# A change to a kernel

A Trainium2 kernel in raw Bass. Each change is traced through the code before it is run; then its result is given, and at the end why.

## The inputs

From the reference program:

~~~python
kernel_name = 'mk_seq_preln_d1_jaxref_r4_aff5db'
_drawn_inputs = setup_inputs
def setup_inputs(seed: int=0):
    np.random.seed(seed)
    _w = jnp.asarray
    def _L0_attn_setup():
        import jax, jax.numpy as jnp
        import numpy as np
        WINDOW = 16
        B, S, E, H = (2, 512, 256, 16)
        HD = E // H
        def _blocked_mask(seq_len: int) -> jnp.ndarray:
            i = jnp.arange(seq_len)[:, None]
            j = jnp.arange(seq_len)[None, :]
            return (j <= i) & (j >= i - WINDOW)
        key = jax.random.key(seed)
        k1, k2, k3, k4, k5, k6 = jax.random.split(key, 6)
        input_embeddings = jax.random.normal(k1, (B, S, E), dtype=jnp.float32)
        token_ids = jax.random.randint(k2, (B, S), 0, 8000, dtype=jnp.int64)
        in_proj_weight = jax.random.normal(k3, (3 * E, E), dtype=jnp.float32) * 0.02
        in_proj_bias = jax.random.normal(k4, (3 * E,), dtype=jnp.float32) * 0.02
        out_proj_weight = jax.random.normal(k5, (E, E), dtype=jnp.float32) * 0.02
        out_proj_bias = jax.random.normal(k6, (E,), dtype=jnp.float32) * 0.02
        return {'input_embeddings': input_embeddings, 'token_ids': token_ids, 'in_proj_weight': in_proj_weight, 'in_proj_bias': in_proj_bias, 'out_proj_weight': out_proj_weight, 'out_proj_bias': out_proj_bias}
    _L0_attn_in = _L0_attn_setup()
    def _L0_ffn_setup():
        import jax, jax.numpy as jnp
        import numpy as np
        D_MODEL = 256
        key = jax.random.key(seed)
        k_x, k_w, k_a1, k_a2 = jax.random.split(key, 4)
        x = jax.random.normal(k_x, (4, 512, D_MODEL), dtype=jnp.float32)
        weight = jax.random.normal(k_w, (D_MODEL, D_MODEL), dtype=jnp.float32) * 0.02
        aux_weight1 = jax.random.normal(k_a1, (D_MODEL, D_MODEL), dtype=jnp.float32) * 0.02
        aux_weight2 = jax.random.normal(k_a2, (D_MODEL, D_MODEL), dtype=jnp.float32) * 0.02
        bias = jnp.zeros((D_MODEL,), dtype=jnp.float32)
        return {'x': x, 'weight': weight, 'aux_weight1': aux_weight1, 'aux_weight2': aux_weight2, 'bias': bias}
    _L0_ffn_in = _L0_ffn_setup()
    _d = {'L0_attn_input_embeddings': _L0_attn_in['input_embeddings'], 'L0_attn_token_ids': _L0_attn_in['token_ids'], 'L0_attn_in_proj_weight': _L0_attn_in['in_proj_weight'], 'L0_attn_in_proj_bias': _L0_attn_in['in_proj_bias'], 'L0_attn_out_proj_weight': _L0_attn_in['out_proj_weight'], 'L0_attn_out_proj_bias': _L0_attn_in['out_proj_bias'], 'L0_ffn_weight': _L0_ffn_in['weight'], 'L0_ffn_aux_weight1': _L0_ffn_in['aux_weight1'], 'L0_ffn_aux_weight2': _L0_ffn_in['aux_weight2'], 'L0_ffn_bias': _L0_ffn_in['bias']}
    _x0 = _d['L0_attn_input_embeddings']
    _d['L0_attn_input_embeddings'] = jax.random.normal(jax.random.fold_in(jax.random.key(seed), 1), (4, 2048, 256), dtype=_x0.dtype)
    del _x0
    return _d
def setup_inputs(seed=0):
    import zlib
    import numpy as np
    out = dict(_drawn_inputs(seed))
    spreads = {'L0_ffn_bias': (0.0, 2.0)}
    factors = {'L0_attn_in_proj_weight': 8.0,
     'L0_attn_in_proj_bias': 8.0,
     'L0_attn_out_proj_weight': 8.0,
     'L0_attn_out_proj_bias': 12.593,
     'L0_ffn_weight': 8.0,
     'L0_ffn_aux_weight1': 8.0,
     'L0_ffn_aux_weight2': 8.0}
    for name, (base, spread) in spreads.items():
        noise = np.random.default_rng([zlib.crc32(name.encode()), seed]).standard_normal(out[name].shape)
        drawn = base * np.exp(spread * noise) if base else spread * noise
        out[name] = jnp.asarray(drawn.astype(out[name].dtype))
    for name, factor in factors.items():
        out[name] = (out[name] * factor).astype(out[name].dtype)
    return out
~~~

## The kernel

This version passes the check below. Parts that the changes do not touch are left out, as marked.

~~~python
from collections import namedtuple
from contextlib import ExitStack
from itertools import count
import concourse.bass as bass
from concourse import mybir
F32 = mybir.dt.float32
BF16 = mybir.dt.bfloat16
F16 = mybir.dt.float16
I32 = mybir.dt.int32
ALU = mybir.AluOpType
ACT = mybir.ActivationFunctionType
AX = mybir.AxisListType
P = 128
BATCH, SEQ, EMB, HEADS = 4, 2048, 256, 16
HD = EMB // HEADS
WINDOW = 16
EPS = 1e-5
CHUNK = 512
CPB = SEQ // CHUNK
NCH = BATCH * CPB
TPC = CHUNK // P
HALVES = EMB // P
KBS = SEQ // P
HG = 4
# ... lines 25 to 33 left out
FAST_ROWS = FAST_DOT + 1
HALF_P = P // 2
PASS_HEADS = HEADS // HALVES
QUADS = PASS_HEADS // 2
KEYS = HALF_P
KBLOCKS = SEQ // KEYS
KPC = CHUNK // KEYS
V_COLS = HD + 1
V_ROW = HALVES * HG * V_COLS
# ... lines 43 to 75 left out
NORM2_LIMIT = 3600.0
BOUND2_LIMIT = 57600.0
BAND = P + WINDOW
FAST_BAND = KEYS + WINDOW
LEAST_SUM = 1e-26
# ... lines 81 to 100 left out
        def sem(name):
            return ctx.enter_context(nc.semaphore(name))
        keep = {
            "ident": sb("ident", [P, P]),
            "w_qkv": sb("w_qkv", [P, HALVES, 3 * EMB]),
            "w_o": sb("w_o", [P, HALVES, EMB]),
            "w_ffn": sb("w_ffn", [P, HALVES, EMB]),
            "bias_qk": sb("bias_qk", [P, 2 * HALVES]),
# ... lines 109 to 116 left out
            "worst": sb("worst", [HEADS, 3, BATCH]),
# ... lines 118 to 135 left out
def load_queries(sp, lay, step, hg, q_parts):
    b, qc = divmod(step, CPB)
    for e in range(2):
        for r in range(len(FAST_Q)):
            rows = slice(e * HALF_P + r * HD, e * HALF_P + (r + 1) * HD)
# ... lines 141 to 143 left out
def load_keys(sp, lay, b, hg, cc, k_parts, scored=None, at=0, parities=(0, 1)):
    tokens = slice(cc * CHUNK, (cc + 1) * CHUNK)
    for e in parities:
        for r in range(len(FAST_K)):
# ... lines 148 to 150 left out
            rows = slice(e * HALF_P + r * HD, e * HALF_P + (r + 1) * HD)
# ... lines 152 to 160 left out
def first_batch(nc, keep, lay, x, w_qkv_t, b_qk, b_v_sides, q_parts, k_parts, guard_keys):
    with ExitStack() as ctx:
# ... lines 163 to 166 left out
        def sem(name):
            return ctx.enter_context(nc.semaphore(name))
        ident, w_qkv, bias_qk, head_of = keep["ident"], keep["w_qkv"], keep["bias_qk"], keep["head_of"]
# ... lines 170 to 220 left out
        worst_done = sem("worst_done")
# ... lines 222 to 262 left out
        def _(pool):
# ... lines 264 to 274 left out
            def set_ones(buffer, done):
                columns = lay["vs"][buffer][:, 0:KBLOCKS * V_ROW].rearrange("p (n d) -> p n d", d=V_COLS)
# ... lines 277 to 301 left out
            for side in range(2):
# ... lines 303 to 305 left out
                pool.wait_ge(consts, 9 + 2 * side)
                pool.affine_select(out=half, in_=half, compare_op=ALU.is_ge, fill=1.0, base=WINDOW,
                                   pattern=[[-1, FAST_BAND]], channel_multiplier=1).then_inc(consts, 1)
                pool.wait_ge(consts, 10 + 2 * side)
            pool.wait_ge(max_done, 2)
            pool.tensor_tensor(product[:], qk_max[:, 0:1], qk_max[:, 1:2], ALU.mult).then_inc(pool_step, 1)
            pool.wait_ge(pool_step, next(pool_steps))
            pool.tensor_copy(keep["worst"][:, 0:2, 0], qk_max[:]).then_inc(worst_done, 1)
            pool.tensor_copy(keep["worst"][:, 2:3, 0], product[:]).then_inc(worst_done, 1)
            pool.wait_ge(cleared, 7)
            pool.tensor_tensor(bound[:], product[:], keep["half_power"][:], ALU.pow).then_inc(pool_step, 1)
            pool.wait_ge(pool_step, next(pool_steps))
# ... lines 318 to 320 left out
        def _(dve):
# ... lines 322 to 364 left out
            def take_v(c):
# ... lines 366 to 368 left out
                for k in range(KPC // 4):
                    dve.wait_ge(v_ready, (c - LATE) * 2 + k + 1)
                    at = (c * KPC + k * 4) * V_ROW
                    dve.tensor_tensor(
                        vs[:, at:at + 4 * V_ROW].rearrange("p (k n d) -> p k n d", k=4, d=V_COLS)[:, :, :, 0:HD],
                        ps_v[:, k * 4:k * 4 + 4].rearrange("p k (n d) -> p k n d", d=HD),
                        keep["bias_v"][:].rearrange("p (n d) -> p n d", d=HD).unsqueeze(1).to_broadcast(
                            [P, 4, HALVES * HG, HD]), ALU.add).then_inc(v_copied, 1)
            def take_norms(c):
                dve.wait_ge(norms_ready, c + 1)
                dve.tensor_reduce(qk_sq[:, c:c + 1], ps_norm[0:HALF_P], AX.X, ALU.max).then_inc(norms_copied, 1)
# ... lines 380 to 398 left out
        def _(act):
            act.wait_ge(bias_qk_in, 16)
            act.activation(bias_qk[:, 0:HALVES], bias_qk[:, 0:HALVES], ACT.Copy, scale=HD ** -0.5).then_inc(q_bias_scaled, 1)
# ... lines 402 to 499 left out
def stream(nc, keep, lay, x, w_o_t, b_o, b_f, w1_t, a1_t, a2, q_parts, k_parts, row_inverse, out):
    with ExitStack() as ctx:
# ... lines 502 to 505 left out
        def sem(name):
            return ctx.enter_context(nc.semaphore(name))
        ident, w_qkv, bias_qk, head_of = keep["ident"], keep["w_qkv"], keep["bias_qk"], keep["head_of"]
        qs, ks = lay["qs"], lay["ks"]
        probs = sb("probs", [P, RING, HG, CHUNK])
        raw = sb("raw", [P, 2, CHUNK])
        ctx_in = sb("ctx_in", [P, HALVES, CHUNK])
        inverse = sb("inverse", [P, HALVES, CHUNK])
        sums = sb("sums", [P, 64])
        sums_floor = sb("sums_floor", [P, 64])
        sums_inv = sb("sums_inv", [P, 64])
        sums_fine = sb("sums_fine", [P, 64])
# ... lines 518 to 530 left out
        d_square = sb("d_square", [P, 2, EMB])
# ... lines 532 to 547 left out
        fine = sb("s_fine", [P, 1])
        bad = sb("s_bad", [P, 1])
        any_bad = sb("s_any_bad", [P, 1])
        over = sb("s_over", [HEADS, 3, BATCH])
        over_any = sb("s_over_any", [HEADS, 1])
        scores = bank("scores", [P, HG, CHUNK])
        outs = bank("outs", [P, 2, CHUNK])
        spare = [bank("spare0", [P, CHUNK]), bank("spare1", [P, CHUNK])]
        dve_step = sem("dve_step")
        dve_steps = count(1)
# ... lines 558 to 562 left out
        summed = sem("summed")
        out_free = sem("out_free")
        ctx_moved = sem("ctx_moved")
        sums_in = sem("sums_in")
        inverted = sem("inverted")
        checked = sem("checked")
# ... lines 569 to 571 left out
        ctx_scaled = sem("ctx_scaled")
# ... lines 573 to 587 left out
        norms_copied = sem("s_norms_copied")
        max_done = sem("s_max_done")
        worst_done = sem("s_worst_done")
        shift_done = sem("s_shift_done")
# ... lines 592 to 601 stand in the diff
        y_ready = sem("s_y_ready")
        x2_done = sem("s_x2_done")
        f_stats_step = sem("s_f_stats_step")
        f_stats_done = sem("s_f_stats_done")
# ... lines 606 to 610 left out
        pre_done = sem("s_pre_done")
        under_done = sem("under_done")
        under_inverted = sem("under_inverted")
        squash_done = sem("s_squash_done")
# ... lines 615 to 622 stand in the diff
        PROJECTED = NCH - CPB
        def unit(u):
            step, r = divmod(u, STEP)
            b, qc = divmod(step, CPB)
            hg, i = divmod(r, KBLOCKS)
# ... lines 628 to 631 left out
        MASKS_PER_BATCH = HALVES * sum(
            masked_columns(qc, kb) is not None for qc in range(CPB) for kb in range(KBLOCKS))
        MASKS_BEFORE = [masks_before(u) for u in range(NCH * STEP + 1)]
        def weighed_at(position):
            return position - LAG if 0 <= position - LAG < NCH * STEP else None
# ... lines 637 to 642 left out
                    found.append((c, at, c + 1 < PROJECTED))
            return found
        block = ctx.enter_context(nc.Block())
        @block.sync
# ... lines 647 to 653 stand in the diff
                    first = (hg * PASS_HEADS + side * HG) * 8
                    sp.dma_start(sums[first:first + HG * 8], raw[HD:P:32, side]).then_inc(sums_in, 16)
            def move_context(step, hg):
                move_sums(step, hg)
                if step:
                    sp.wait_ge(y_ready, step * 2)
                for side in range(2):
                    for c in range(HG):
                        rows = slice((side * HG + c) * HD, (side * HG + c + 1) * HD)
                        sp.dma_start(ctx_in[rows, hg], raw[32 * c:32 * c + HD, side]).then_inc(ctx_moved, 16)
            def spread_inverse(step, hg):
                n = step * HALVES + hg
                sp.wait_ge(inverted, n + 1)
                heads = row_inverse[hg * PASS_HEADS:(hg + 1) * PASS_HEADS]
                if step:
                    sp.wait_ge(inverse_in, (n - 1) * 16)
                sp.dma_start(heads.rearrange("h (k t) -> (h k) t", t=HALF_P), sums_inv[hg * HALF_P:(hg + 1) * HALF_P]
                             ).then_inc(inverse_out, 16)
                sp.wait_ge(inverse_out, (n + 1) * 16)
                if step:
                    sp.wait_ge(ctx_scaled, n - 1)
                sp.dma_start(inverse[:, hg], heads.unsqueeze(1).to_broadcast([PASS_HEADS, HD, CHUNK])
                             ).then_inc(inverse_in, 16)
# ... lines 677 to 741 left out
            for dst, src in ((a1t, a1_t), (a2s, a2), (w1t, w1_t)):
# ... lines 743 to 745 left out
                sp.dma_start(dst[:], src.partition_broadcast(P)).then_inc(rest_in, 16)
            for step in range(NCH):
                run_step(step)
            start_chunk(NCH - 1, NCH * STEP - TPC)
# ... lines 750 to 756 stand in the diff
            sp.wait_ge(stored, NCH * TPC * 16)
        @block.gpsimd
        def _(pool):
            bias = keep["bias_o"][:].unsqueeze(1).to_broadcast([P, TPC, EMB])
            def rsqrt(step):
                pool.wait_ge(stats_done, step + 1)
                pool.tensor_tensor(var_eps[:], mean_var[:, :, 1], keep["eps"][:], ALU.add).then_inc(pool_step, 1)
                pool.wait_ge(pool_step, next(pool_steps))
# ... lines 765 to 775 left out
            def f_rsqrt(c):
                pool.wait_ge(f_stats_done, c + 1)
                pool.tensor_tensor(f_var_eps[:], f_mean_var[:, :, 1], keep["eps"][:], ALU.add).then_inc(pool_step, 1)
                pool.wait_ge(pool_step, next(pool_steps))
                pool.tensor_tensor(f_rstd[:], f_var_eps[:], keep["minus_half"][:], ALU.pow).then_inc(f_rstd_done, 1)
            def guard_of(b):
                pool.wait_ge(max_done, 2 * b + 2)
                pool.tensor_tensor(product[:], qk_max[:, 0:1], qk_max[:, 1:2], ALU.mult).then_inc(pool_step, 1)
                pool.wait_ge(pool_step, next(pool_steps))
                pool.tensor_copy(keep["worst"][:, 0:2, b + 1], qk_max[:]).then_inc(worst_done, 1)
                pool.tensor_copy(keep["worst"][:, 2:3, b + 1], product[:]).then_inc(worst_done, 1)
                pool.tensor_tensor(bound[:], product[:], keep["half_power"][:], ALU.pow).then_inc(pool_step, 1)
                pool.wait_ge(pool_step, next(pool_steps))
# ... lines 789 to 792 left out
            def finished(op):
                op.then_inc(pool_step, 1)
                pool.wait_ge(pool_step, next(pool_steps))
# ... lines 796 to 816 left out
            for step in range(NCH):
# ... lines 818 to 830 left out
                    f_rsqrt(step - 1)
                if projects:
                    square(step, 2)
                    square(step, 3)
                    if step % CPB == CPB - 1:
                        guard_of(step // CPB)
            add_bias(NCH - 1)
            pool.wait_ge(fine_ready, 3)
            pool.partition_all_reduce(any_bad[:], bad[:], P, bass.bass_isa.ReduceOp.max).then_inc(all_bad, 1)
            for t in range(TPC):
                column = slice(t, t + 1)
                pool.wait_ge(f_stats_done, TAIL + t + 1)
                pool.tensor_tensor(f_var_eps[:, column], f_mean_var[:, t, 1:2], keep["eps"][:, column], ALU.add
                                   ).then_inc(pool_step, 1)
                pool.wait_ge(pool_step, next(pool_steps))
                pool.tensor_tensor(f_rstd[:, column], f_var_eps[:, column], keep["minus_half"][:, column], ALU.pow
                                   ).then_inc(f_rstd_done, 1)
        @block.vector
        def _(dve):
            def mask(u):
# ... lines 851 to 854 left out
                keep_row = keep["allowed"][:, at:at + cols].unsqueeze(1).to_broadcast([P, HG, cols])
                dve.tensor_tensor(tiles, tiles, keep_row, ALU.mult).then_inc(masked, 1)
            def evacuate(step, hg):
                n = step * HALVES + hg
                dve.wait_ge(summed, (n + 1) * KBLOCKS)
                if n:
                    dve.wait_ge(ctx_moved, n * 128)
                    dve.wait_ge(sums_in, n * 32)
                dve.tensor_copy(raw[:, 0], outs[:, 0])
                dve.tensor_copy(raw[:, 1], outs[:, 1]).then_inc(out_free, 1)
            def invert(c, hg):
                n = c * HALVES + hg
                rows = slice(hg * HALF_P, (hg + 1) * HALF_P)
                dve.wait_ge(sums_in, n * 32 + 32)
                dve.tensor_scalar(sums_floor[rows], sums[rows], SUM_FLOOR, None, ALU.max).then_inc(dve_step, 1)
                dve.wait_ge(checked, n)
                if c == 0:
                    dve.wait_ge(fine_set, 1)
                dve.scalar_tensor_tensor(out=sums_fine[rows], in0=sums[rows], scalar=LEAST_SUM, in1=sums_fine[rows],
                                         op0=ALU.is_ge, op1=ALU.mult).then_inc(checked, 1)
                dve.wait_ge(dve_step, next(dve_steps))
                if c:
                    dve.wait_ge(inverse_out, (n - 1) * 16)
                dve.reciprocal(sums_inv[rows], sums_floor[rows]).then_inc(inverted, 1)
            def scale_context(c, half):
                dve.wait_ge(ctx_moved, (c * HALVES + half + 1) * 128)
                dve.wait_ge(inverse_in, (c * HALVES + half + 1) * 16)
                dve.tensor_tensor(ctx_in[:, half], ctx_in[:, half], inverse[:, half], ALU.mult).then_inc(ctx_scaled, 1)
# ... lines 883 to 907 left out
            def take_qk(step, j):
# ... lines 909 to 914 left out
                dve.tensor_scalar(qk_f[:, j % 2], spare[0][:], scale, bias_qk[:, j:j + 1], ALU.mult, ALU.add
                                  ).then_inc(dve_step, 1)
                dve.wait_ge(dve_step, next(dve_steps))
# ... lines 918 to 927 left out
            def take_v(step, half):
                b, qc = (0, step + LATE) if step < 0 else divmod(step + CPB, CPB)
                dve.wait_ge(v_ready, (step + LATE) * 2 + half + 1)
                if step >= CPB:
                    dve.wait_ge(summed, (b - 1) * CPB * STEP)
                at = (qc * KPC + half * 4) * V_ROW
                columns = lay["vs"][b % 2][:, at:at + 4 * V_ROW].rearrange(
                    "p (k n d) -> p k n d", k=4, d=V_COLS)[:, :, :, 0:HD]
                dve.tensor_tensor(
                    columns, spare[0][:].rearrange("p (k n d) -> p k n d", k=4, d=HD),
                    keep["bias_v"][:].rearrange("p (n d) -> p n d", d=HD).unsqueeze(1).to_broadcast(
                        [P, 4, HALVES * HG, HD]), ALU.add).then_inc(dve_step, 1)
                dve.wait_ge(dve_step, next(dve_steps))
                dve.tensor_tensor(columns, columns, spare[1][:].rearrange("p (k n d) -> p k n d", k=4, d=HD),
                                  ALU.add).then_inc(v_copied, 1)
            def take_norms(step):
# ... lines 944 to 948 left out
                dve.tensor_copy(both, spare[0][0:HALF_P]).then_inc(dve_step, 1)
                dve.wait_ge(dve_step, next(dve_steps))
                dve.tensor_tensor(both, both, spare[1][0:HALF_P], ALU.add).then_inc(dve_step, 1)
                dve.wait_ge(dve_step, next(dve_steps))
# ... lines 953 to 955 left out
            def take_maxima(b):
                dve.wait_ge(norms_copied, 2 * CPB * (b + 1))
                if b:
                    dve.wait_ge(worst_done, 2 * b)
                for w in range(2):
                    dve.tensor_reduce(qk_max[:, w:w + 1], qk_sq[:, w], AX.X, ALU.max).then_inc(max_done, 1)
# ... lines 962 to 966 left out
            def add_attention(c, pair):
                dve.wait_ge(biased, c + 1)
                dve.wait_ge(y_ready, c * 2 + pair + 1)
                tiles = x2s[c % 2][:, 2 * pair:2 * pair + 2]
                dve.tensor_tensor(tiles, tiles, spare[0][:].rearrange("p (t e) -> p t e", t=2), ALU.add
                                  ).then_inc(dve_step, 1)
                dve.wait_ge(dve_step, next(dve_steps))
# ... lines 974 to 1003 left out
            def add_f_bias(c, pair):
# ... lines 1005 to 1010 left out
                dve.tensor_tensor(tiles, spare[0][:].rearrange("p (t e) -> p t e", t=2),
                                  keep["bias_f"][:].unsqueeze(1).to_broadcast([P, 2, EMB]), ALU.add).then_inc(dve_step, 1)
                dve.wait_ge(dve_step, next(dve_steps))
                dve.tensor_tensor(tiles, tiles, spare[1][:].rearrange("p (t e) -> p t e", t=2), ALU.add
# ... lines 1015 to 1017 left out
            def invert_under(c, quarter):
                dve.wait_ge(under_done, c + 1)
                columns = quarter_of(t_under, quarter)
                if quarter == 3:
                    dve.reciprocal(columns, columns).then_inc(under_inverted, 1)
                else:
                    dve.reciprocal(columns, columns)
            def settled(op):
# ... lines 1026 to 1037 stand in the diff
                    dve.wait_ge(pre_done, c * 2 + 2)
                    settled(dve.tensor_scalar(at, at, TANH_EDGE, -TANH_EDGE, ALU.min, ALU.max))
                    settled(dve.tensor_tensor(d_square[:], at, at, ALU.mult))
                elif part == 1:
                    settled(dve.tensor_scalar(d_under[:], d_square[:], TANH_UNDER[0], TANH_UNDER[1], ALU.mult, ALU.add))
                    settled(dve.tensor_tensor(d_under[:], d_under[:], d_square[:], ALU.mult))
                elif part == 2:
                    settled(dve.scalar_tensor_tensor(d_under[:], d_under[:], TANH_UNDER[2], d_square[:], ALU.add, ALU.mult))
                    settled(dve.tensor_scalar(d_under[:], d_under[:], TANH_UNDER[3], 1.0, ALU.add, ALU.mult))
                elif part == 3:
                    settled(dve.tensor_scalar(d_over[:], d_square[:], TANH_OVER[0], TANH_OVER[1], ALU.mult, ALU.add))
                    settled(dve.tensor_tensor(d_over[:], d_over[:], d_square[:], ALU.mult))
                elif part == 4:
                    settled(dve.scalar_tensor_tensor(d_over[:], d_over[:], TANH_OVER[2], d_square[:], ALU.add, ALU.mult))
                    settled(dve.scalar_tensor_tensor(d_over[:], d_over[:], TANH_OVER[3], d_square[:], ALU.add, ALU.mult))
                elif part == 5:
                    settled(dve.scalar_tensor_tensor(d_over[:], d_over[:], TANH_OVER[4], d_square[:], ALU.add, ALU.mult))
# ... lines 1055 to 1059 left out
                else:
                    columns = quarter_of(d_under, part - 7)
# ... lines 1062 to 1065 left out
            def run_step(step):
# ... lines 1067 to 1069 left out
                for r in range(STEP):
# ... lines 1071 to 1123 left out
                    for stage in range(2):
                        if step * STEP + r == FOLD_AT[stage][-1] + 1:
                            take_fold(stage)
                    if finishes:
                        if r == LAG + 5:
                            invert(f, 1)
                        if r == 19:
                            scale_context(f, 1)
                        for pair in range(2):
                            if r == Y_AT[pair][-1] + 1:
                                add_attention(f, pair)
                            if r == Y_AT[pair][-1] + 2:
                                f_statistics(f, pair)
                        if r == 34:
# ... lines 1138 to 1163 stand in the diff
                    dve.wait_ge(biased, NCH)
                    dve.wait_ge(f_rstd_done, NCH - 1)
                dve.wait_ge(y_ready, 2 * TAIL + t + 1)
                dve.tensor_tensor(x2[:, t], x2[:, t], scores[:, t, 0:EMB], ALU.add).then_inc(x2_done, 1)
# ... lines 1168 to 1171 left out
            def tail_normalise(t):
                if t == 0:
                    dve.wait_ge(f_turned, NCH - 1)
                dve.wait_ge(f_stats_done, TAIL + t + 1)
                dve.wait_ge(f_rstd_done, TAIL + t + 1)
                dve.tensor_scalar(f_xn[:, t], x2[:, t], f_mean_var[:, t, 0:1], f_rstd[:, t:t + 1],
                                  ALU.subtract, ALU.mult).then_inc(f_xn_done, 1)
            def tail_bias(t):
                if t == 0:
                    dve.wait_ge(stored, (NCH - 1) * TPC * 16)
                dve.wait_ge(f_ready, 2 * TAIL + t + 1)
                dve.tensor_tensor(pre[:, t], scores[:, t, EMB:], keep["bias_f"][:], ALU.add).then_inc(pre_done, 1)
# ... lines 1184 to 1196 stand in the diff
            tail_sum(0)
            tail_bias(2)
            tail_sum(1)
            tail_bias(3)
            tail_sum(2)
            tail_sum(3)
            dve.wait_ge(all_bad, 1)
            dve.tensor_copy(keep["flag"][:], any_bad[0:1]).then_inc(keep["flag_ready"], 1)
        @block.scalar
        def _(act):
# ... lines 1207 to 1209 left out
            for u in range(NCH * STEP):
                step, r = divmod(u, STEP)
                for slot in range(2):
                    act.wait_ge(scored, 2 * u + slot + 1)
                    if slot == 0 and u >= RING:
                        act.wait_ge(summed, u - RING + 1)
# ... lines 1216 to 1219 left out
            def tail_copy(t):
                act.wait_ge(f_turned, TAIL + t + 1)
                if t == 0:
                    act.wait_ge(f_ready, (NCH - 1) * 2)
                act.activation(f_xt[:, :, t * P:(t + 1) * P], spare[t % 2][:, 0:EMB].rearrange("p (k i) -> p k i", k=HALVES),
                               ACT.Copy).then_inc(f_turn_copied, 1)
# ... lines 1226 to 1237 stand in the diff
            tail_squash(0)
            tail_copy(3)
            tail_squash(1)
            tail_squash(2)
            tail_squash(3)
        @block.tensor
        def _(pe):
            def score(u, slot):
# ... lines 1246 to 1250 left out
                for quarter in range(4):
                    side, part = divmod(quarter, 2)
                    group = hg * QUADS + side * 2 + slot
                    cols = slice(quarter * 32, quarter * 32 + 32)
                    keys = slice(kb * KEYS + part * 32, kb * KEYS + part * 32 + 32)
                    for e in range(2):
                        rows = slice(e * HALF_P, e * HALF_P + FAST_ROWS)
# ... lines 1258 to 1260 left out
            def weigh(u):
                b, qc, hg, i, kb = unit(u)
                if i == 0:
                    if u:
                        pe.wait_ge(out_free, u // KBLOCKS)
# ... lines 1266 to 1279 left out
                last.then_inc(summed, 1)
            def turned_tiles(tiles, pair, k):
                for t in (2 * pair, 2 * pair + 1):
                    for c in range(4):
                        for part in range(2):
                            rows = slice(part * HALF_P, part * HALF_P + HALF_P)
                            at = (k * TPC + t) * HALF_P
                            last = pe.matmul(spare[part][32 * c:32 * c + 32, at:at + HALF_P],
                                             tiles[rows, t, k * P + 32 * c:k * P + 32 * c + 32], ident[rows, rows],
                                             start=True, stop=True)
                return last
            def product(at, weights, moving, k):
                for c in range(4):
                    for part in range(2):
                        rows = slice(part * HALF_P, part * HALF_P + HALF_P)
                        last = pe.matmul(spare[part][32 * c:32 * c + 32, at:at + EMB], weights(rows, c), moving[rows],
                                         start=(k == 0), stop=(k == HALVES - 1))
                return last
            def fold_ffn(stage, i):
                half, k = divmod(i, HALVES)
                if i == 0:
                    if stage == 0:
# ... lines 1302 to 1320 stand in the diff
                if i == 3:
                    last.then_inc(turned, 1)
            def project_qk(step, j, i):
                n, k = divmod(i, HALVES)
# ... lines 1325 to 1331 left out
                last = product(n * EMB, lambda rows, c: w_qkv[rows, k, j * P + 32 * c:j * P + 32 * c + 32],
# ... lines 1333 to 1335 left out
            def project_v(step, half, i):
# ... lines 1337 to 1346 left out
                for k in range(HALVES):
                    for c in range(4):
                        side, part_keys = divmod(c, 2)
                        keys = slice(kb * KEYS + part_keys * 32, kb * KEYS + part_keys * 32 + 32)
                        for part in range(2):
                            rows = slice(part * HALF_P, part * HALF_P + HALF_P)
# ... lines 1353 to 1357 left out
            def sum_squares(step):
                pe.wait_ge(squared, step * 4 + 4)
                pe.wait_ge(v_copied, (step + LATE) * 2 + 1)
                for k in range(HALVES):
                    for w in range(2):
                        for part in range(2):
                            rows = slice(part * HALF_P, part * HALF_P + HALF_P)
# ... lines 1365 to 1367 left out
            def project_out(c, pair, i):
                half, k = divmod(i, HALVES)
                t = 2 * pair + half
                if i == 0:
                    if pair:
                        pe.wait_ge(x2_done, c * 2 + 1)
                    else:
                        pe.wait_ge(ctx_scaled, c * HALVES + 2)
# ... lines 1376 to 1383 left out
                if i == 3:
                    last.then_inc(y_ready, 1)
# ... lines 1386 to 1454 left out
            def tail_out(t):
                for k in range(HALVES):
                    last = pe.matmul(scores[:, t, 0:EMB], ctx_in[:, k, t * P:(t + 1) * P], keep["w_o"][:, k],
                                     start=(k == 0), stop=(k == HALVES - 1))
                last.then_inc(y_ready, 1)
            def tail_turn(t):
                pe.wait_ge(f_xn_done, 2 * TAIL + t + 1)
                if t == 0:
                    pe.wait_ge(pre_done, (NCH - 1) * 2)
                if t >= 2:
                    pe.wait_ge(f_turn_copied, 2 * TAIL + t - 1)
                for k in range(HALVES):
                    last = pe.transpose(spare[t % 2][:, k * P:(k + 1) * P], f_xn[:, t, k * P:(k + 1) * P], ident[:])
                last.then_inc(f_turned, 1)
            def tail_project(t):
                pe.wait_ge(f_turn_copied, 2 * TAIL + t + 1)
                pe.wait_ge(x2_done, 2 * TAIL + t + 1)
                for k in range(HALVES):
# ... lines 1473 to 1481 stand in the diff
            tail_project(0)
            tail_turn(2)
            tail_project(1)
            tail_turn(3)
# ... lines 1486 to 1492 left out
def exact_project(nc, sems, passed, banks, keep, x, b_v, q_exact, k_exact, v_ones):
    with ExitStack() as ctx:
        def sb(name, shape, dt=F32):
            return ctx.enter_context(nc.sbuf_tensor(name, shape, dt))
        def sem(name):
            return sems.enter_context(nc.semaphore(name))
        ident, w_qkv, bias_qk = keep["ident"], keep["w_qkv"], keep["bias_qk"]
# ... lines 1500 to 1533 left out
        def project_sync(sp):
            sp.sem_inc(stored, BEGUN)
            sp.dma_start(bias_v[:], b_v.partition_broadcast(P)).then_inc(bias_in, 16)
            with sp.Fori(0, BATCH) as b:
                for cc in range(CPB):
# ... lines 1539 to 1541 left out
                    sp.dma_start(xin[:], x_tiles[bass.ds(c, 1)].rearrange("o p t e -> (o p) t e")).then_inc(x_in, 16)
# ... lines 1543 to 1553 left out
            sp.wait_ge(stored, NCH * STORES + BEGUN)
# ... lines 1555 to 1562 left out
        def project_vector(dve):
            dve.wait_ge(bias_in, 16)
            dve.wait_ge(ones_set, 1)
            with dve.Fori(0, NCH) as c:
# ... lines 1567 to 1589 left out
                for half in range(HALVES):
                    for side in range(2):
# ... lines 1592 to 1594 left out
                        dve.tensor_tensor(
                            vaug[:, half * 2 + side, :, :, 0:HD],
                            ps_v[:, :, at:at + HG * HD].rearrange("p t (h d) -> p t h d", h=HG),
                            bias_v[:, natural:natural + HG * HD].rearrange("p (h d) -> p h d", h=HG).unsqueeze(
                                1).to_broadcast([P, TPC, HG, HD]), ALU.add).then_inc(v_copied, 1)
# ... lines 1600 to 1630 left out
def exact_attend(nc, sems, passed, banks, keep, q_exact, k_exact, row_guards, v_ones, context):
    with ExitStack() as ctx:
        def sb(name, shape, dt=F32):
            return ctx.enter_context(nc.sbuf_tensor(name, shape, dt))
        def sem(name):
            return sems.enter_context(nc.semaphore(name))
# ... lines 1637 to 1646 left out
        sums = sb("g_sums", [P, CHUNK])
        ctx_t = sb("g_ctx", [P, CHUNK])
        scores, outs = banks[:, 0:HG], banks[:, HG]
# ... lines 1650 to 1664 left out
        summed = sem("g_summed")
# ... lines 1666 to 1691 left out
        def attend_sync(sp):
            def body(n, par, g):
                def rows_of(parts_dram, part):
# ... lines 1695 to 1698 left out
                for r in range(len(Q_ROWS)):
                    rows = slice(r * HD, (r + 1) * HD)
                    sp.dma_start(qs[rows], rows_of(q_exact, Q_ROWS[r])).then_inc(loaded, 16)
                    sp.dma_start(ks[rows], rows_of(k_exact, K_ROWS[r])).then_inc(loaded, 16)
                sp.dma_start(vs[:].rearrange("p k h n -> p (k h n)"),
                             v_ones[bass.ds(n, 1), par].rearrange("o p k n -> (o p) (k n)")).then_inc(loaded, 16)
# ... lines 1705 to 1723 left out
            sp.wait_ge(ctx_out, 2 * PAIRS * CPB * HG * 16)
        def attend_tensor(pe):
            def body(n, par, g):
# ... lines 1727 to 1740 left out
                pe.transpose(outs[0:ROWS, 0:P], row_max[:], keep["ident"][:]).then_inc(turned, 1)
                pe.wait_ge(guard_in, g * 16 + 16)
                for u in range(UNITS):
# ... lines 1744 to 1760 left out
                    last.then_inc(summed, 1)
# ... lines 1762 to 1771 left out
            dve.tensor_copy(ident_bf[:], keep["ident"][:]).then_inc(consts, 1)
# ... lines 1773 to 1810 left out
def exact_finish(nc, sems, passed, banks, keep, x, context, out):
    with ExitStack() as ctx:
        def sb(name, shape, dt=F32):
            return ctx.enter_context(nc.sbuf_tensor(name, shape, dt))
        def sem(name):
            return sems.enter_context(nc.semaphore(name))
        ident = keep["ident"]
        ctx_in = sb("f_ctx_in", [P, CPB, HALVES, CHUNK])
# ... lines 1819 to 1834 left out
        y_ready = sem("y_ready")
# ... lines 1836 to 1987 left out
def exact(nc, keep, x, b_v, q_exact, k_exact, row_guards, v_ones, context, out):
    with ExitStack() as ctx:
        met = ctx.enter_context(nc.semaphore("met"))
        passed = ctx.enter_context(nc.semaphore("passed"))
        banks = ctx.enter_context(nc.psum_tensor("e_banks", [P, 8, CHUNK], F32))
# ... lines 1993 to 2077 left out
~~~

## The check

Each version is built for the chip and then run in the instruction-level simulator with its race detector on. The run must end, and the outputs must be finite and agree with the reference within bounds. A version can fail by a data race, a semaphore race, a deadlock, NaN or inf, wrong values, a read of memory that it has not written, or a refusal by the build. The simulator fills memory that was never written with NaN and refuses most reads of bytes that still belong to an earlier tile. The race detector takes semaphore waits and drains, with what follows from them, as order. Queue order serves between TensorE's matmuls and transposes, except in the row-tile case below; on another engine it does not order a compute instruction's write after an earlier compute instruction's read, whatever the distance. It also counts as data races, when nothing orders them, two engines on one PSUM bank and 32-partition quadrant, reads included; two matmuls from different row tiles of one tiling mode into one bank and quadrant; and two Pool instructions in which different Q7 cores both read or both write the same 16 partitions, the cores being counted from each operand's start partition. A wait on an engine's compute instruction covers its earlier compute instructions. Most reads of SBUF or PSUM bytes last written under another tensor's name are refused, padding included.

## Change 1, to the kernel above

~~~diff
--- before.py
+++ after.py
@@ -592,10 +592,9 @@
         guard_done = sem("s_guard_done")
         ffn_in = sem("ffn_in")
         rest_in = sem("rest_in")
-        a12_ready = sem("a12_ready")
-        a12_copied = sem("a12_copied")
-        ffn_ready = sem("ffn_ready")
-        ffn_copied = sem("ffn_copied")
+        folded = sem("folded")
+        fold_taken = sem("fold_taken")
+        picks_set = sem("picks_set")
         parts_out = sem("s_parts_out")
         x2_in = sem("x2_in")
         biased = sem("s_biased")
@@ -615,8 +614,10 @@
         result_done = sem("s_result_done")
         stored = sem("s_stored")
         fine_ready = sem("fine_ready")
+        tail_picked = sem("tail_picked")
         over_step = sem("over_step")
         all_bad = sem("all_bad")
+        picks = d_square[:, :, 0:HG * HD]
         a1t, a2s, w1t, a12 = f_xn[:, 0:2], f_xn[:, 2:4], pre[:, 0:2], pre[:, 2:4]
         x_tiles = x.rearrange("(c t p) e -> c p t e", t=TPC, p=P)
         out_tiles = out.rearrange("(c t p) e -> c p t e", t=TPC, p=P)
@@ -647,7 +648,7 @@
         def _(sp):
             def move_sums(step, hg):
                 done = step * HALVES + hg + 1
-                sp.wait_ge(out_free, done)
+                sp.wait_ge(out_free, done + (done == NCH * HALVES))
                 if step:
                     sp.wait_ge(inverted, done - HALVES)
                 for side in range(2):
@@ -750,7 +751,6 @@
             for t in range(TPC):
                 store_result(NCH - 2, t, NCH * STEP)
             move_sums(NCH - 1, 1)
-            spread_inverse(NCH - 1, 1)
             for t in range(TPC):
                 sp.wait_ge(result_done, TAIL + t + 1)
                 sp.dma_start(out_tiles[NCH - 1][:, t], pre[:, t]).then_inc(stored, 16)
@@ -1026,12 +1026,12 @@
                 op.then_inc(dve_step, 1)
                 dve.wait_ge(dve_step, next(dve_steps))
             def take_fold(stage):
-                dve.wait_ge((a12_ready, ffn_ready)[stage], 1)
-                folded = (a12, keep["w_ffn"][:])[stage]
-                dve.tensor_copy(folded, spare[0][:].rearrange("p (h n) -> p h n", n=EMB)).then_inc(dve_step, 1)
+                dve.wait_ge(folded, stage + 1)
+                product_of = (a12, keep["w_ffn"][:])[stage]
+                dve.tensor_copy(product_of, spare[0][:].rearrange("p (h n) -> p h n", n=EMB)).then_inc(dve_step, 1)
                 dve.wait_ge(dve_step, next(dve_steps))
-                dve.tensor_tensor(folded, folded, spare[1][:].rearrange("p (h n) -> p h n", n=EMB), ALU.add
-                                  ).then_inc((a12_copied, ffn_copied)[stage], 1)
+                dve.tensor_tensor(product_of, product_of, spare[1][:].rearrange("p (h n) -> p h n", n=EMB), ALU.add
+                                  ).then_inc(fold_taken, 1)
             def own_tanh(c, part):
                 at = pre[:, 2:4]
                 if part == 0:
@@ -1138,26 +1138,49 @@
                             f_mean_variance(f)
                         if r in (38, 39):
                             f_normalise(f, r - 38)
+            def set_picks():
+                rows_of = ident[:].rearrange("p (c d) -> p c d", d=32)
+                dve.tensor_copy(picks[:, 0].rearrange("p (c d) -> p c d", d=HD),
+                                rows_of[:, :, HD:HD + 1].to_broadcast([P, HG, HD])).then_inc(picks_set, 1)
+                dve.tensor_copy(picks[:, 1].rearrange("p (c d) -> p c d", d=HD), rows_of[:, :, 0:HD]
+                                ).then_inc(picks_set, 1)
             dve.memset(sums_fine[:], 1.0).then_inc(fine_set, 1)
             for step in range(NCH):
                 run_step(step)
-            f = NCH - 1
+            def check_last():
+                rows = slice(HALF_P, P)
+                dve.wait_ge(sums_in, NCH * HALVES * 32)
+                dve.wait_ge(checked, 2 * NCH - 1)
+                dve.scalar_tensor_tensor(out=sums_fine[rows], in0=sums[rows], scalar=LEAST_SUM, in1=sums_fine[rows],
+                                         op0=ALU.is_ge, op1=ALU.mult).then_inc(checked, 1)
+                dve.wait_ge(checked, 2 * NCH)
+                dve.tensor_reduce(fine[:], sums_fine[:], AX.X, ALU.min).then_inc(fine_ready, 1)
+                dve.wait_ge(fine_ready, 1)
+                dve.tensor_scalar(bad[:], fine[:], -1.0, 1.0, ALU.mult, ALU.add).then_inc(fine_ready, 1)
+                dve.wait_ge(worst_done, 2 * (BATCH - 1))
+                dve.tensor_scalar(over[:, 0:2], keep["worst"][:, 0:2], NORM2_LIMIT, None, ALU.is_ge).then_inc(over_step, 1)
+                dve.tensor_scalar(over[:, 2:3], keep["worst"][:, 2:3], BOUND2_LIMIT, None, ALU.is_ge).then_inc(over_step, 1)
+                dve.wait_ge(over_step, 2)
+                dve.tensor_reduce(over_any[:], over[:], AX.XY, ALU.max).then_inc(over_step, 1)
+                dve.wait_ge(fine_ready, 2)
+                dve.wait_ge(over_step, 3)
+                dve.tensor_tensor(bad[0:HEADS], bad[0:HEADS], over_any[:], ALU.max).then_inc(fine_ready, 1)
+            def tail_scale(t):
+                columns = slice(t * P, (t + 1) * P)
+                dve.wait_ge(tail_picked, 1)
+                if t == 0:
+                    dve.wait_ge(ctx_scaled, 2 * NCH - 1)
+                dve.reciprocal(inverse[:, 1, columns], outs[:, 1, columns]).then_inc(dve_step, 1)
+                dve.wait_ge(dve_step, next(dve_steps))
+                dve.wait_ge(tail_picked, 2)
+                dve.tensor_tensor(ctx_in[:, 1, columns], outs[:, 0, columns], inverse[:, 1, columns], ALU.mult
+                                  ).then_inc(ctx_scaled, 1)
+            set_picks()
             add_squashed(TAIL - 1)
-            evacuate(f, 1)
-            invert(f, 1)
-            dve.wait_ge(checked, 2 * NCH)
-            dve.tensor_reduce(fine[:], sums_fine[:], AX.X, ALU.min).then_inc(fine_ready, 1)
-            dve.wait_ge(fine_ready, 1)
-            dve.tensor_scalar(bad[:], fine[:], -1.0, 1.0, ALU.mult, ALU.add).then_inc(fine_ready, 1)
-            dve.wait_ge(worst_done, 2 * (BATCH - 1))
-            dve.tensor_scalar(over[:, 0:2], keep["worst"][:, 0:2], NORM2_LIMIT, None, ALU.is_ge).then_inc(over_step, 1)
-            dve.tensor_scalar(over[:, 2:3], keep["worst"][:, 2:3], BOUND2_LIMIT, None, ALU.is_ge).then_inc(over_step, 1)
-            dve.wait_ge(over_step, 2)
-            dve.tensor_reduce(over_any[:], over[:], AX.XY, ALU.max).then_inc(over_step, 1)
-            dve.wait_ge(fine_ready, 2)
-            dve.wait_ge(over_step, 3)
-            dve.tensor_tensor(bad[0:HEADS], bad[0:HEADS], over_any[:], ALU.max).then_inc(fine_ready, 1)
-            scale_context(f, 1)
+            dve.wait_ge(summed, 2 * NCH * KBLOCKS)
+            dve.wait_ge(ctx_moved, (2 * NCH - 1) * 128)
+            dve.wait_ge(sums_in, (2 * NCH - 1) * 32)
+            dve.tensor_copy(raw[:, 0], outs[:, 0]).then_inc(out_free, 1)
             x2 = x2s[TAIL % 2]
             def tail_add(t):
                 if t == 0:
@@ -1184,13 +1207,18 @@
             def tail_sum(t):
                 dve.wait_ge(squash_done, TAIL + t + 1)
                 dve.tensor_tensor(pre[:, t], pre[:, t], x2[:, t], ALU.add).then_inc(result_done, 1)
+            tail_scale(0)
+            tail_scale(1)
             tail_add(0)
+            tail_scale(2)
+            tail_normalise(0)
             tail_add(1)
-            tail_normalise(0)
+            tail_scale(3)
+            tail_normalise(1)
             tail_add(2)
-            tail_normalise(1)
+            check_last()
+            tail_normalise(2)
             tail_add(3)
-            tail_normalise(2)
             tail_bias(0)
             tail_normalise(3)
             tail_bias(1)
@@ -1226,12 +1254,10 @@
             def tail_squash(t):
                 act.wait_ge(pre_done, 2 * TAIL + t + 1)
                 act.activation(pre[:, t], pre[:, t], ACT.Tanh).then_inc(squash_done, 1)
-            act.wait_ge(out_free, 2 * NCH)
-            act.wait_ge(y_ready, 2 * (NCH - 1))
-            for side in range(2):
-                for c in range(HG):
-                    rows = slice((side * HG + c) * HD, (side * HG + c + 1) * HD)
-                    act.dma_start(ctx_in[rows, 1], raw[32 * c:32 * c + HD, side]).then_inc(ctx_moved, 16)
+            act.wait_ge(summed, 2 * NCH * KBLOCKS)
+            act.wait_ge(ctx_moved, (2 * NCH - 1) * 128)
+            act.wait_ge(sums_in, (2 * NCH - 1) * 32)
+            act.activation(raw[:, 1], outs[:, 1], ACT.Copy).then_inc(out_free, 1)
             tail_copy(0)
             tail_copy(1)
             tail_copy(2)
@@ -1302,19 +1328,19 @@
                         pe.wait_ge(ffn_in, 3 * 16)
                         pe.wait_ge(v_copied, (LATE + 1) * 2)
                     else:
-                        pe.wait_ge(a12_copied, 1)
-                left, right, done = ((a1t, a2s, a12_ready), (w1t, a12, ffn_ready))[stage]
+                        pe.wait_ge(fold_taken, 1)
+                left, right = ((a1t, a2s), (w1t, a12))[stage]
                 last = product(half * EMB, lambda rows, c: left[rows, k, half * P + 32 * c:half * P + 32 * c + 32],
                                right[:, k], k)
                 if i == 3:
-                    last.then_inc(done, 1)
+                    last.then_inc(folded, 1)
             def turn(step, i):
                 if i == 0:
                     pe.wait_ge(xn_done, step * 2 + 2)
                     if step == 0:
                         pe.wait_ge(v_copied, LATE * 2)
                     if step == 1:
-                        pe.wait_ge(ffn_copied, 1)
+                        pe.wait_ge(fold_taken, 2)
                     if step > 1:
                         pe.wait_ge(pre_done, step * 2 - 2)
                 last = turned_tiles(xin, i // 2, i % 2)
@@ -1473,9 +1499,17 @@
                     last = pe.matmul(scores[:, t, EMB:], f_xt[:, k, t * P:(t + 1) * P], keep["w_ffn"][:, k],
                                      start=(k == 0), stop=(k == HALVES - 1))
                 last.then_inc(f_ready, 1)
-            pe.wait_ge(ctx_scaled, NCH * HALVES)
+            pe.wait_ge(picks_set, 2)
+            pe.wait_ge(out_free, 2 * NCH + 1)
+            pe.wait_ge(y_ready, 2 * (NCH - 1))
+            for what in range(2):
+                for side in range(2):
+                    last = pe.matmul(outs[side * HALF_P:(side + 1) * HALF_P, 1 - what], picks[:, what], raw[:, side],
+                                     start=True, stop=True)
+                last.then_inc(tail_picked, 1)
             pe.wait_ge(exped, 2 * NCH * STEP)
             for t in range(TPC):
+                pe.wait_ge(ctx_scaled, NCH * HALVES + t)
                 tail_out(t)
             tail_turn(0)
             tail_turn(1)
~~~

### Trace

1. The hunks in order.
   - Semaphores: `a12_ready`, `a12_copied`, `ffn_ready` and `ffn_copied` become `folded` and `fold_taken`. `picks_set` and `tail_picked` are new.
   - `picks` is a view of `d_square[:, :, 0:64]`.
   - SP: `move_sums` waits `out_free` at 33 for the last half. The last `spread_inverse` is removed.
   - DVE `take_fold` uses the merged semaphores.
   - DVE tail: `set_picks`, `check_last` and `tail_scale` are added. The last `evacuate`, `invert` and `scale_context` are removed. One copy into `raw[:, 0]` remains.
   - DVE call order: `tail_scale(0..3)` is interleaved, `tail_normalise` moves earlier, and `check_last()` now stands after `tail_normalise(1)` and `tail_add(2)`.
   - ACT: eight DMAs are replaced by a copy of `outs[:, 1]` into `raw[:, 1]`.
   - PE: folds use the merged semaphores. Four selecting matmuls write `outs`. `tail_out(t)` waits per tile on `ctx_scaled`.
   - The gpsimd block has no hunk.

2. Folds. PE stage 0 ends with `folded`=1. DVE waits 1, copies, and increments `fold_taken` to 1. PE stage 1 waits `fold_taken` 1 and ends with `folded`=2. DVE waits 2 and takes `fold_taken` to 2, and `turn(1, 0)` waits 2. Each semaphore has one incrementing engine, and stage 1 cannot start before stage 0 is taken, so no increment can be mistaken for another.

3. `out_free`. NCH=16, so there are 32 halves. The loop's evacuations n=0..30 give 31. Can ACT's increment meet an earlier wait? ACT waits `summed` at `2 * NCH * KBLOCKS`. The last `weigh` group waits `out_free` 31 (`u // KBLOCKS` at i == 0) before it adds to `summed`, so 31 is already reached. DVE and ACT then add one each, giving 33. `move_sums` waits 32+1 and PE waits 33, so both need the two copies. Closed.

4. `raw`. DVE and ACT both wait `ctx_moved` 31*128 and `sums_in` 31*32 before they overwrite it, which covers the earlier DMAs. Afterwards SP's DMA and PE only read it. DVE reads PSUM bank `outs[:, 0]` and ACT reads bank `outs[:, 1]`, which are different banks, so no collision arises.

5. `picks`. `ident` viewed as (c d) with d=32 gives column 32c+16, broadcast over 16, for `picks[:, 0]`, and columns 32c..32c+15 for `picks[:, 1]`. Both are [128, 64]. Are older `d_square` readers done? The printed `own_tanh` readers go through `settled`, which increments `dve_step` and waits on it. PE waits `picks_set` 2. Closed on the printed lines.

6. Matmuls. K=128, M=64 and N=512 fp32 fill one bank, with output starting at partition 0 or 64. Row side*64+c*16+d takes sum row 32c+16 in `outs[:, 1]` and context row 32c+d in `outs[:, 0]`, which matches `ctx_in` rows `(side * HG + c) * HD`. Could rows 32c+17..31 carry NaN into the product with 0? The `weigh` lines that fill them are left out. The base copies all 128 partitions of `outs` into `raw` under a check that rejects unwritten reads, but finiteness is not visible on the printed lines. This stays open but unsupported as a fault.

7. `tail_scale`. It waits `tail_picked` 1 before `outs[:, 1]` is inverted, while PE may write the other bank. It waits 2 before reading `outs[:, 0]`. The multiply has one PSUM input and one SBUF input, which the Trainium skill allows: a VectorE instruction may take at most one tensor from PSUM. `inverse[:, 1]` had DVE as its last reader, in `scale_context(14, 1)`. `ctx_scaled` reaches 31 from n=0..30, so the wait for `2 * NCH - 1` is met. PE readers of `ctx_in[:, 1]` are covered because PE waits `y_ready` 30 before the selecting matmuls. The tail increments carry `ctx_scaled` to 32..35, and `tail_out(t)` waits 32+t. These counts agree.

8. `check_last` data. `move_sums(15, 1)` waits `inverted` 30; 31 increments remain available. `sums_in` reaches 32*32, `checked` reaches 31 and then 32. The accesses are ordered. Its three `fine_ready` increments now come later than before, so who waits on them?

9. The Pool tail, unchanged, reads in order: `add_bias(NCH - 1)`, then `pool.wait_ge(fine_ready, 3)`, then `partition_all_reduce`, and only then the loop over t that waits `f_stats_done` and ends with `.then_inc(f_rstd_done, 1)`. So no tail rstd can be made before `fine_ready` is 3.

10. DVE's new order: `tail_scale(0)`, `tail_scale(1)`, `tail_add(0)`, `tail_scale(2)`, `tail_normalise(0)`. `tail_add(0)` waits `f_rstd_done` at `NCH - 1` = 15 and `y_ready` 31, where PE's `tail_out(0)` supplies the latter after `ctx_scaled` 32. `tail_normalise(0)` waits `f_rstd_done` at TAIL+0+1. `result_done` waits and `out_tiles[NCH - 1]` make TAIL = 15, so the value is 16.

11. Can 16 come from inside the step loop? The printed call is `f_rsqrt(step - 1)`, one increment each. With step up to 15, the argument runs to 14, which gives 15 increments; this agrees with the `NCH - 1` wait in `tail_add`. The sixteenth is the t=0 pass of Pool's tail loop.

12. The cycle: DVE sits in `tail_normalise(0)` waiting `f_rstd_done` 16. Pool sits at `fine_ready` 3, before the instruction that would supply it. `fine_ready` is incremented only by `check_last` in the DVE stream, three calls further on: after `tail_add(1)`, `tail_scale(3)`, `tail_normalise(1)` and `tail_add(2)`. Waits on one engine run in program order, so DVE cannot reach `check_last`. In the version before, the checks stood ahead of every tail normalisation, so Pool was released in time.

13. Could another engine break it? `fine_ready` has no other printed increment, and ACT, PE and SP increment neither semaphore. PE stops in `tail_turn(0)` at `f_xn_done`, ACT at `f_turned`, and SP at `result_done`. All follow from the DVE and Pool cycle.

14. Weighing: steps 2 to 8 give no race, and the open question in step 6 has no printed fault. The cycle of step 12 does not depend on timing and stands on every schedule, before any last-chunk result. The forecast is a run that never ends.

Verdict before the run: it deadlocks (chance of passing: 3 in 100).

### Result

The version deadlocked.

~~~text
DeadlockException: Deadlock detected!
simulate(): machine quiescent with 29 timeline(s) still parked — deadlock:
  core 0 I-11831: parked on SemWait { wait: SyncWait { sync_type: semaphore, id: 187, ant_name: Some("s_f_turned"), wait_mode: sem_ge_imm, wait_value: Some(16), wait_reg: None }, receive_overhead_ns: 4 }
  core 0 I-2301: parked on SemWait { wait: SyncWait { sync_type: semaphore, id: 194, ant_name: Some("s_result_done"), wait_mode: sem_ge_imm, wait_value: Some(16), wait_reg: None }, receive_overhead_ns: 0 }
  core 0 I-3179: parked on SemWait { wait: SyncWait { sync_type: semaphore, id: 196, ant_name: Some("fine_ready"), wait_mode: sem_ge_imm, wait_value: Some(3), wait_reg: None }, receive_overhead_ns: 35 }
[cut]
~~~

## Trying a fix

Step 12 found this cycle. I-3179 is Pool at `fine_ready` 3; I-11831 (`s_f_turned` 16) and I-2301 (`s_result_done` 16) are ACT and SP behind it, as in step 13. Pool must make the tail `f_rstd` before waiting for checks; this keeps `check_last` late. The message is cut.

~~~diff
--- before.py
+++ after.py
@@ -836,6 +836,4 @@
                         guard_of(step // CPB)
             add_bias(NCH - 1)
-            pool.wait_ge(fine_ready, 3)
-            pool.partition_all_reduce(any_bad[:], bad[:], P, bass.bass_isa.ReduceOp.max).then_inc(all_bad, 1)
             for t in range(TPC):
                 column = slice(t, t + 1)
@@ -846,4 +844,6 @@
                 pool.tensor_tensor(f_rstd[:, column], f_var_eps[:, column], keep["minus_half"][:, column], ALU.pow
                                    ).then_inc(f_rstd_done, 1)
+            pool.wait_ge(fine_ready, 3)
+            pool.partition_all_reduce(any_bad[:], bad[:], P, bass.bass_isa.ReduceOp.max).then_inc(all_bad, 1)
         @block.vector
         def _(dve):
~~~

Pool's tail passes now depend only on `f_stats_done`, so `tail_normalise(0)` gets `f_rstd_done` 16 and DVE goes on to `check_last`. Its `fine_ready` 3 then releases the reduction, and DVE waits `all_bad` only at its end. No count changes, and `bad` and `any_bad` keep their semaphores. What remains is a fault the deadlock hid: an ordering gap in left-out lines. None is visible, so passing is likely. Chance of passing: 83 in 100.

The patched version passed the check.

The run confirms that the cycle is gone and that no second fault of change 1 shows in the simulator; the patched version was not run on a chip. The lines that increment `f_stats_done` for the last chunk are left out, so that Pool's four passes are released without the checks rests on those lines and on the run. The patch cures the fault and keeps `check_last` late. It gives up the chance for `partition_all_reduce` to run before Pool's last pass. Calling `check_last()` before `tail_normalise(0)` is another place to mend, untested here, and would undo part of the new order.

## Why change 1 failed

The rule is that each engine meets its waits in its own order, so a wait may not stand ahead of increments which the engine it waits for needs first. It comes from the code and from the message. Before the change, the checks ran ahead of every tail normalisation, which released Pool. A chip would hang too: the Trainium skill's page on debugging hangs lists unsatisfiable semaphore waits as a usual cause.

The trace in hindsight. The forecast was right, and steps 9 to 12 decided it.

Step 12 is false in "three calls further on": four calls stand between `tail_normalise(0)` and `check_last()`, which is therefore the fifth call after it.

Step 13 is false in "PE stops in `tail_turn(0)` at `f_xn_done`". Before that, `tail_out(3)` waits `ctx_scaled` at 32+3 = 35. Only `tail_scale(0)` to `tail_scale(2)` have run, giving 34, because `tail_scale(3)` also follows `tail_normalise(0)`.

Step 6's doubt about NaN is settled for the simulator: the patched version keeps the same matmuls, since the patch alters only Pool. Steps 3 and 11 rest partly on left-out call sites and guards.

To carry over. When a block of increments is moved later within one engine's stream, check every wait on them in other engines, and whether what follows that wait supplies a semaphore that the first engine now needs before it reaches the block.
